# Decoder block with ALiBi attention, long convolution and top-two experts

A Trainium2 kernel in raw Bass, and a series of changes to it. Each change is traced through the code, then its result is given.

The kernel runs three phases on one core: attention over all batches, a convolution over products of context features, and a routed expert MLP. In the attention phase each engine has its own program, and `steps` walks the batches while the 16 heads of a batch are taken in the order of `HEADS`. For each head TensorE writes scores to PSUM, VectorE adds the `alibi` tile and finds the maximum, ScalarE takes exponentials and their sums, and TensorE transposes the probabilities and multiplies by `v`; meanwhile the engines prepare the next batch's normalised rows, projections and stacked `q_stack` and `k_stack`. Four `alibi` tiles are reused in rotation, scores and probabilities are double-buffered, and `ps_proj` is shared by the projections and the transposes of `xn` and `o_norm`. Counting semaphores such as `alibi_ready`, `max_ready`, `probs_ready` and `xt_kept` order every hand-over between engines.

## The inputs

The reference program's inputs, by name, type and shape:

~~~text
x: float32 [16, 256, 512]
ctx_2048: float32 [16, 256, 512]
L0_attn_Wq: float32 [512, 512]
L0_attn_bq: float32 [512]
L0_attn_Wk: float32 [512, 512]
L0_attn_bk: float32 [512]
L0_attn_Wv: float32 [512, 512]
L0_attn_bv: float32 [512]
L0_attn_Wo: float32 [512, 512]
L0_attn_bo: float32 [512]
L0_attn_slopes: float32 [16]
L0_xattn_ssm_kernel: float32 [32, 512]
L0_xattn_D: float32 [32]
L0_ffn_router_gate: float32 [8, 512]
L0_ffn_expert_gate_up: float32 [8, 512, 512]
L0_ffn_expert_down: float32 [8, 256, 512]
~~~

## The kernel

This version passes the check below. Parts that the changes do not touch are left out, as marked.

~~~python
from contextlib import ExitStack
import concourse.bass as bass
from concourse import mybir
F32 = mybir.dt.float32
F32R = mybir.dt.float32r
BF16 = mybir.dt.bfloat16
I32 = mybir.dt.int32
U32 = mybir.dt.uint32
ALU = mybir.AluOpType
ACT = mybir.ActivationFunctionType
AX_X = mybir.AxisListType.X
P = 128
EPS = 1e-5
ds = bass.ds
RSQRT_MAGIC = 1597463007.0
NEWTON_STEPS = 3
RSTD_OPS = 1 + 4 * NEWTON_STEPS
def wait_apart(engine, semaphore, value, passed):
    engine.wait_ge(semaphore, value)
    engine.sem_inc(passed, 1)
def reciprocal_sqrt(pool, out, variance, var_eps, scratch, step, count, done, passed):
    pool.tensor_scalar(var_eps, variance, EPS, None, ALU.add).then_inc(step, 1)
    wait_apart(pool, step, count + 1, passed)
    pool.tensor_scalar(out.bitcast(I32), var_eps.bitcast(I32), -0.5, RSQRT_MAGIC, ALU.mult, ALU.add).then_inc(step, 1)
    n = 2
    for i in range(NEWTON_STEPS):
        wait_apart(pool, step, count + n, passed)
        pool.tensor_tensor(scratch, var_eps, out, ALU.mult).then_inc(step, 1)
        wait_apart(pool, step, count + (n + 1), passed)
        pool.tensor_tensor(scratch, scratch, out, ALU.mult).then_inc(step, 1)
        wait_apart(pool, step, count + (n + 2), passed)
        pool.tensor_scalar(scratch, scratch, -0.5, 1.5, ALU.mult, ALU.add).then_inc(step, 1)
        wait_apart(pool, step, count + (n + 3), passed)
        last = pool.tensor_tensor(out, out, scratch, ALU.mult)
        n += 4
# ... lines 36 to 38 left out
def build_decoder(nc, x, ctx_t, wq_t, bq, wk_t, bk, wv_t, bv, wo_t, bo, slopes,
                  ssm_kernel, ssm_d, router_t, gate_up, down, out):
    B, T, E = x.shape
    H = slopes.shape[0]
    DH = E // H
    TT = T // P
    EC = E // P
    NT = B * TT
    HPC = P // DH
    Q_SCALE = DH ** -0.5
    SH = ssm_kernel.shape[0]
    SD = T // SH
    NE = router_t.shape[1]
    FI = down.shape[1]
# ... lines 53 to 55 left out
    with ExitStack() as whole:
        def sem(name):
            return whole.enter_context(nc.semaphore(name))
        def sbuf(name, shape, dt=F32, scope=whole):
            return scope.enter_context(nc.sbuf_tensor(name, shape, dt))
        def psum(name, shape, scope):
            return scope.enter_context(nc.psum_tensor(name, shape, F32))
# ... lines 63 to 66 left out
        all_moments = sbuf("all_moments", [P, NT, 2])
        all_rstd = sbuf("all_rstd", [P, NT])
        var_eps = sbuf("var_eps", [P, NT])
        newton = sbuf("newton", [P, NT])
        xn = sbuf("xn", [P, TT, E])
        kernel_pad = nc.dram_tensor("kernel_pad", [SH, P + E], F32)
        N_TOK = B * T
        TOP = 2
        N_TILES = TOP * N_TOK // P + NE
        META = 8
        ID, SCORE, EXPERT = 0, 1, 3
        ROW = E + META
        NO_TOKEN = 1.0e6
        sorted_rows = nc.dram_tensor("sorted_rows", [N_TILES * P, ROW], F32)
        expert_out = nc.dram_tensor("expert_out", [TOP * N_TOK, E], F32)
        with ExitStack() as scope:
            def sb(name, shape, dt=F32):
                return sbuf(name, shape, dt, scope)
            ALIBI_BUFS = 4
            stats = sb("stats", [P, TT, 6])
            moments = sb("moments", [P, TT, 2])
            rstd = sb("rstd", [P, TT])
            wq = sb("wq", [P, EC, E])
            wk = sb("wk", [P, EC, E])
            wv = sb("wv", [P, EC, E])
            wo = sb("wo", [P, EC, E])
            bq_col = sb("bq_col", [P, EC])
            bk_col = sb("bk_col", [P, EC])
            bv_row = sb("bv_row", [P, E])
            bo_row = sb("bo_row", [P, E])
            slope_row = sb("slope_row", [P, H])
            slope_scaled = sb("slope_scaled", [P, H])
            dist_i = sb("dist_i", [P, T + P], I32)
            dist = sb("dist", [P, T + P])
            dist_neg = sb("dist_neg", [P, T + P])
            alibi = [sb(f"alibi{i}", [P, T + P]) for i in range(ALIBI_BUFS)]
            kernel_row = sb("kernel_row", [SH, P + E])
# ... lines 104 to 161 left out
            o_kept = sem("o_kept")
            def after(k, par):
                return (k, 1) if par == 0 else (k + 1, 0)
            def before(k, par):
                return (k, 0) if par == 1 else (k - 1, 1)
            def batch(k, par):
                return k * 2 + par
            def head(k, par, h):
                return k * (2 * H) + (par * H + h)
            HEADS = [c * HPC + r for r in range(HPC) for c in range(EC)]
            STACK_LOADS = 6 * 16
            def is_first(k, par, h=0):
                return isinstance(k, int) and k == 0 and par == 0 and h < 2
            def steps(eng, emit):
                emit(0, 0, False, True)
                with eng.Fori(0, B // 2 - 1) as k:
                    emit(k, 1, True, True)
                    emit(k + 1, 0, True, True)
                emit(B // 2 - 1, 1, True, False)
            block = scope.enter_context(nc.Block())
            @block.sync
            def _(sp):
                def load_x(first, n, loaded):
                    sp.dma_start(x_res[:, first * TT:(first + n) * TT, :],
                                 x_tiles[:, first * TT:(first + n) * TT, :]).then_inc(loaded, 16)
                load_x(0, 1, x_load[0])
                for w, src in ((wq, wq_t), (wk, wk_t), (wv, wv_t)):
                    sp.dma_start(w[:], src.rearrange("(c p) f -> p c f", p=P)).then_inc(wqkv_load, 16)
                load_x(1, 1, x_load[1])
                sp.dma_start(wo[:], wo_t.rearrange("(c p) f -> p c f", p=P)).then_inc(wo_load, 16)
                load_x(2, B // 2 - 2, x_rest_load)
                load_x(B // 2, B // 2, x_rest_load)
                sp.wait_ge(free_row_step, 2)
                sp.dma_start(sorted_rows.rearrange("(k p) c -> p k c", p=P),
                             free_row[:].unsqueeze(1).to_broadcast([P, N_TILES, ROW])).then_inc(free_rows_store, 16)
                sp.wait_ge(kernel_ready, 3)
                sp.dma_start(kernel_pad[:, :], kernel_row[:]).then_inc(kernel_store, 16)
                sp.wait_ge(kernel_store, 16)
                sp.wait_ge(free_rows_store, 16)
            @block.gpsimd
            def _(pool):
                for dst, src in ((bq_col, bq), (bk_col, bk)):
                    pool.dma_start(dst[:], src).then_inc(small_load, 16)
                for dst, src in ((bv_row, bv), (bo_row, bo), (slope_row, slopes)):
                    pool.dma_start(dst[:], src.partition_broadcast(P)).then_inc(small_load, 16)
                pool.dma_start(d_col[:], ssm_d.rearrange("(h o) -> h o", o=1)).then_inc(small_load, 16)
                pool.dma_start(kernel_row[:, P:], ssm_kernel).then_inc(small_load, 16)
                pool.memset(ident[:], 0.0).then_inc(consts, 1)
                pool.wait_ge(consts, 1)
                pool.affine_select(out=ident[:], in_=ident[:], compare_op=ALU.not_equal, fill=1.0, base=0,
                                   pattern=[[-1, P]], channel_multiplier=1).then_inc(consts, 1)
                pool.iota(dist_i[:], pattern=[[-1, T + P]], base=P, channel_multiplier=1).then_inc(consts, 1)
                pool.memset(kernel_row[:, 0:P], 0.0).then_inc(kernel_ready, 1)
                pool.memset(free_row[:], 0.0).then_inc(free_row_step, 1)
                pool.wait_ge(free_row_step, 1)
                pool.memset(free_row[:, E + ID:E + ID + 1], NO_TOKEN).then_inc(free_row_step, 1)
                def rstd_of(k, par):
                    wait_apart(pool, moments_ready, batch(k, par) * TT + TT, passed)
                    reciprocal_sqrt(pool, rstd[:], moments[:, :, 1], var_eps[:, 0:TT], newton[:, 0:TT], rstd_step,
                                    batch(k, par) * RSTD_OPS, rstd_ready, passed)
                def add_output_bias(k, par):
                    b = batch(k, par)
                    pool.wait_ge(small_load, 16 * 7)
                    wait_apart(pool, xn_ready, b * TT + TT, passed)
                    for tt in range(TT):
                        tile = x_res[:, ds(b * TT + tt, 1), :].rearrange("p o e -> p (o e)")
                        pool.tensor_tensor(tile, tile, bo_row[:], ALU.add).then_inc(bias_added, 1)
                def stack(k, par, r, q_part):
                    b = batch(k, par)
                    wait_apart(pool, q_kept if q_part else k_kept, b * (2 * EC) + 2 * EC, passed)
                    if not is_first(k, par):
                        wait_apart(pool, scores_ready, head(k, par, r * EC) + EC - H, passed)
                    to, parts = (q_stack, (q_hi, q_lo, q_hi)) if q_part else (k_stack, (k_hi, k_hi, k_lo))
                    for n, part in enumerate(parts):
                        pool.dma_start(to[n * DH:n * DH + DH, r, :, :], part[r * DH:r * DH + DH, :, :])\
                            .then_inc(stack_load[r], 16)
                STACK_ORDER = [(0, True), (1, True), (0, False), (1, False), (2, True), (2, False), (3, True), (3, False)]
                rstd_of(0, 0)
                add_output_bias(0, 0)
                for r, q_part in STACK_ORDER:
                    stack(0, 0, r, q_part)
                def step(k, par, has_before, has_after):
                    for i in range(H):
                        if has_after and i == 1:
                            rstd_of(*after(k, par))
                        if has_after and i == 5:
                            add_output_bias(*after(k, par))
                        if has_after and i >= H - 8:
                            stack(*after(k, par), *STACK_ORDER[i - (H - 8)])
                steps(pool, step)
            @block.tensor
            def _(pe):
                def x_transposes(k, par, bank_read, read):
                    b = batch(k, par)
                    pe.wait_ge(xn_ready, b * TT + TT)
                    for half in range(2):
                        if bank_read is not None:
                            pe.wait_ge(bank_read, read + half)
                        for c in range(2):
                            for tt in range(TT):
                                e = 2 * half + c
                                last = pe.transpose(ps_proj[:, half, c * T + tt * P:c * T + tt * P + P],
                                                    xn[:, tt, e * P:e * P + P], ident[:])
                        last.then_inc(xt_done, 1)
                def q_or_k(k, par, half, w, done):
                    b = batch(k, par)
                    if w is wq:
                        pe.wait_ge(xt_kept, b * 2 + 2)
                    else:
                        pe.wait_ge(q_kept, b * (2 * EC) + (4 * half + 4))
                    for c in range(2):
                        f = 2 * half + c
# ... lines 274 to 277 left out
                def v_rows(k, par, tt):
                    pe.wait_ge(k_kept, batch(k, par) * (2 * EC) + (4 * tt + 4))
                    for e in range(EC):
                        last = pe.matmul(ps_proj[:, tt, :], xn_t[:, e, tt * P:tt * P + P], wv[:, e, :],
                                         start=(e == 0), stop=(e == EC - 1))
                    last.then_inc(v_done, 1)
                def o_transposes(k, par, v_read):
                    pe.wait_ge(o_kept, batch(k, par) * TT + TT)
                    for half in range(2):
                        if v_read is not None:
                            pe.wait_ge(v_kept, v_read + half)
                        for c in range(2):
                            for tt in range(TT):
                                e = 2 * half + c
                                last = pe.transpose(ps_proj[:, half, c * T + tt * P:c * T + tt * P + P],
                                                    o_norm[:, tt, e * P:e * P + P], ident[:])
                        last.then_inc(ot_done, 1)
                def output_rows(k, par, tt):
                    pe.wait_ge(ot_kept, batch(k, par) * 2 + 2)
                    for e in range(EC):
                        last = pe.matmul(ps_proj[:, tt, :], o_t[:, e, tt * P:tt * P + P], wo[:, e, :],
                                         start=(e == 0), stop=(e == EC - 1))
                    last.then_inc(wo_done, 1)
                def scores(k, par, h):
                    b = batch(k, par)
                    r, c = h // EC, h % EC
                    if c == 0:
                        pe.wait_ge(stack_load[r], b * STACK_LOADS + STACK_LOADS)
                    if not is_first(k, par, h):
                        pe.wait_ge(max_ready, head(k, par, h) - 1)
                    for tt in range(TT):
                        last = pe.matmul(ps_scores[h % 2][:, tt, :], q_stack[:, r, c, tt * P:tt * P + P],
                                         k_stack[:, r, c, :], start=True, stop=True)
                    last.then_inc(scores_ready, 1)
                def probs_transposes(k, par, h):
                    pe.wait_ge(probs_ready, head(k, par, h) + 1)
                    if not is_first(k, par, h):
                        pe.wait_ge(probs_t_kept[h % 2], batch(k, par) * (H // 2) + h // 2)
                    for jt in range(TT):
                        for tt in range(TT):
# ... lines 318 to 322 left out
                    if h == 0:
                        pe.wait_ge(v_kept, b * TT + TT)
                        if not is_first(k, par):
                            pe.wait_ge(o_kept, b * TT)
                    pe.wait_ge(probs_t_kept[h % 2], b * (H // 2) + (h // 2 + 1))
                    features = slice(HEADS[h] * DH, HEADS[h] * DH + DH)
                    for tt in range(TT):
                        for jt in range(TT):
                            last = pe.matmul(ps_o[:, tt, features], probs_t[h % 2][:, jt, tt * P:tt * P + P],
                                             v[par][:, jt, features], start=(jt == 0), stop=(jt == TT - 1))
                    last.then_inc(pv_ready, 1)
                def step(k, par, has_before, has_after):
                    b, prev, nxt = batch(k, par), before(k, par), after(k, par)
                    for h in range(H):
                        if h + 2 < H:
                            scores(k, par, h + 2)
                        elif has_after:
                            scores(*nxt, h + 2 - H)
                        if has_before and h == 1:
                            o_transposes(*prev, b * TT + 1)
                        if has_before and h in (2, 3):
                            output_rows(*prev, h - 2)
                        if has_after and h == 4:
                            if has_before:
                                x_transposes(*nxt, x1_ready, b * TT - TT + 1)
                            else:
                                x_transposes(*nxt, v_kept, 1)
                        if has_after and h in (5, 6):
                            q_or_k(*nxt, h - 5, wq, q_done)
                        if has_after and h in (7, 8):
                            q_or_k(*nxt, h - 7, wk, k_done)
                        if has_after and h in (9, 10):
                            v_rows(*nxt, h - 9)
                        probs_transposes(k, par, h)
                        if h:
                            pv(k, par, h - 1)
                        elif has_before:
                            pv(*prev, H - 1)
                pe.wait_ge(consts, 2)
                x_transposes(0, 0, None, 0)
                pe.wait_ge(wqkv_load, 48)
# ... lines 364 to 378 left out
            def _(dve):
# ... lines 380 to 388 left out
                def token_moments(k, par):
                    wait_apart(dve, stats_ready, batch(k, par) * TT + TT, passed)
                    for tt in range(TT):
                        dve.bn_aggr(moments[:, tt, :], stats[:, tt, :]).then_inc(moments_ready, 1)
                def normalise(k, par, tt):
                    dve.wait_ge(rstd_ready, batch(k, par) + 1)
                    dve.tensor_scalar(xn[:, tt, :], tile_of(k, par, tt), moments[:, tt, 0:1], rstd[:, tt:tt + 1],
                                      ALU.subtract, ALU.mult).then_inc(xn_ready, 1)
                def keep_q(k, par, half):
                    n = batch(k, par) * (2 * EC) + half * 4
                    dve.wait_ge(q_done, batch(k, par) * 2 + (half + 1))
                    if half == 0 and not is_first(k, par):
                        for r in range(HPC):
                            dve.wait_ge(stack_load[r], batch(k, par) * STACK_LOADS)
                    for c in range(2):
                        f = 2 * half + c
                        dve.tensor_scalar(q_hi[:, f, :], ps_proj[:, half, c * T:c * T + T], bq_col[:, f:f + 1], None,
                                          ALU.add).then_inc(q_kept, 1)
                    for c in range(2):
                        f = 2 * half + c
                        dve.wait_ge(q_kept, n + (1 + c))
                        dve.scalar_tensor_tensor(q_lo[:, f, :], ps_proj[:, half, c * T:c * T + T], bq_col[:, f:f + 1],
                                                 q_hi[:, f, :], ALU.add, ALU.subtract).then_inc(q_kept, 1)
                def keep_k_lo(k, par, half):
                    n = batch(k, par) * (2 * EC) + half * 4
                    for c in range(2):
                        f = 2 * half + c
                        dve.wait_ge(k_kept, n + (2 + c))
                        dve.scalar_tensor_tensor(k_lo[:, f, :], ps_proj[:, half, c * T:c * T + T], bk_col[:, f:f + 1],
                                                 k_hi[:, f, :], ALU.add, ALU.subtract).then_inc(k_kept, 1)
                def keep_v(k, par, tt):
                    dve.wait_ge(v_done, batch(k, par) * TT + (tt + 1))
                    dve.tensor_tensor(v[par][:, tt, :], ps_proj[:, tt, :], bv_row[:], ALU.add).then_inc(v_kept, 1)
                def score_max(k, par, h):
                    g = head(k, par, h)
                    if not is_first(k, par, h):
                        dve.wait_ge(probs_ready, g - 1)
                    dve.wait_ge(alibi_ready, g + 1)
                    wait_apart(dve, scores_ready, g + 1, passed)
                    for tt in range(TT):
                        last = dve.tensor_tensor_reduce(neg_scores[h % 2][:, tt, :], ps_scores[h % 2][:, tt, :],
                                                        alibi[h % ALIBI_BUFS][:, P - P * tt:P - P * tt + T], -Q_SCALE, 3e38,
                                                        ALU.add, ALU.min, neg_max[par][:, h, tt:tt + 1])
                    last.then_inc(max_ready, 1)
                def keep_probs_t(k, par, h):
                    g = head(k, par, h)
                    dve.wait_ge(probs_t_ready, g + 1)
                    if not is_first(k, par, h):
                        dve.wait_ge(pv_ready, g - 1)
                    dve.tensor_copy(probs_t[h % 2][:], ps_probs_t[h % 2][:]).then_inc(probs_t_kept[h % 2], 1)
                def keep_o(k, par):
                    b = batch(k, par)
                    dve.wait_ge(pv_ready, b * H + H)
                    dve.reciprocal(inv_sum[:], row_sum[par][:]).then_inc(inv_ready, 1)
                    dve.wait_ge(inv_ready, b + 1)
                    for tt in range(TT):
                        dve.tensor_tensor(o_norm[:, tt, :].rearrange("p (h d) -> p h d", d=DH),
                                          ps_o[:, tt, :].rearrange("p (h d) -> p h d", d=DH),
                                          inv_sum[:, tt, :].unsqueeze(2).to_broadcast([P, H, DH]),
                                          ALU.mult).then_inc(o_kept, 1)
                def add_attention(k, par, tt):
                    b = batch(k, par)
# ... lines 451 to 454 left out
                def x1_statistics(k, par):
                    b = batch(k, par)
                    dve.wait_ge(x1_ready, b * TT + TT)
                    for tt in range(TT):
                        dve.bn_stats(all_stats[:, ds(b * TT + tt, 1), :].rearrange("p o s -> p (o s)"),
                                     tile_of(k, par, tt)).then_inc(x1_stats, 1)
                def step(k, par, has_before, has_after):
                    prev, nxt = before(k, par), after(k, par)
                    for h in range(H):
                        if h == 0 and has_before:
                            keep_probs_t(*prev, H - 1)
                        if h and (h - 1) % 2:
                            keep_probs_t(k, par, h - 1)
                        if h + 1 < H:
                            score_max(k, par, h + 1)
                        elif has_after:
                            score_max(*nxt, 0)
                        if has_before and h == 0:
                            keep_o(*prev)
                        if has_before and h in (3, 4):
                            add_attention(*prev, h - 3)
                        if has_before and h == 12:
                            x1_statistics(*prev)
                        if has_after:
                            if h == 0:
                                token_stats(*nxt)
                                token_moments(*nxt)
                            if h in (2, 3):
                                normalise(*nxt, h - 2)
                            if h in (6, 7):
                                keep_q(*nxt, h - 6)
                            if h in (8, 9):
                                keep_k_lo(*nxt, h - 8)
                            if h in (10, 11):
                                keep_v(*nxt, h - 10)
# ... lines 490 to 494 left out
                dve.wait_ge(small_load, 16 * 7)
                dve.tensor_copy(dist[:], dist_i[:]).then_inc(alibi_step, 1)
                dve.wait_ge(alibi_step, 1)
                dve.tensor_scalar(dist_neg[:], dist[:], -1.0, None, ALU.mult).then_inc(alibi_step, 1)
                dve.wait_ge(alibi_step, 2)
                dve.tensor_tensor(dist_neg[:], dist_neg[:], dist[:], ALU.min).then_inc(alibi_step, 1)
                dve.tensor_scalar(slope_scaled[:], slope_row[:], 1 / Q_SCALE, None, ALU.mult).then_inc(alibi_step, 1)
                dve.tensor_tensor(kernel_row[:, P:P + 1], kernel_row[:, P:P + 1], d_col[:],
                                  ALU.add).then_inc(kernel_ready, 2)
# ... lines 504 to 518 left out
            def _(act):
                def keep_xt(k, par):
                    for half in range(2):
                        act.wait_ge(xt_done, batch(k, par) * 2 + (half + 1))
                        act.activation(xn_t[:, 2 * half:2 * half + 2, :], ps_proj[:, half, :], ACT.Copy)\
                            .then_inc(xt_kept, 1)
                def keep_k_hi(k, par, half):
                    act.wait_ge(k_done, batch(k, par) * 2 + (half + 1))
                    if half == 0 and not is_first(k, par):
                        for r in range(HPC):
                            act.wait_ge(stack_load[r], batch(k, par) * STACK_LOADS)
                    if half:
                        act.wait_ge(k_kept, batch(k, par) * (2 * EC) + 4)
                    for c in range(2):
                        f = 2 * half + c
                        act.activation(k_hi[:, f, :], ps_proj[:, half, c * T:c * T + T], ACT.Identity,
                                       bias=bk_col[:, f:f + 1]).then_inc(k_kept, 1)
                def keep_ot(k, par):
                    for half in range(2):
                        act.wait_ge(ot_done, batch(k, par) * 2 + (half + 1))
                        act.activation(o_t[:, 2 * half:2 * half + 2, :], ps_proj[:, half, :], ACT.Copy)\
                            .then_inc(ot_kept, 1)
                def head_alibi(k, par, i):
                    if not (isinstance(k, int) and k == 0 and par == 0 and i < ALIBI_BUFS):
                        act.wait_ge(max_ready, head(k, par, i) + (1 - ALIBI_BUFS))
                    act.activation(alibi[i % ALIBI_BUFS][:], dist_neg[:], ACT.Copy,
                                   scale=slope_scaled[:, HEADS[i]:HEADS[i] + 1]).then_inc(alibi_ready, 1)
                def exponentials(k, par, h):
                    g = head(k, par, h)
                    act.wait_ge(max_ready, g + 1)
                    if not is_first(k, par, h):
                        act.wait_ge(probs_t_ready, g - 1)
                    for tt in range(TT):
                        last = act.activation(probs[h % 2][:, tt, :], neg_scores[h % 2][:, tt, :], ACT.Exp,
                                              bias=neg_max[par][:, h, tt:tt + 1], scale=-1.0,
                                              accum_out=row_sum[par][:, tt, HEADS[h]:HEADS[h] + 1])
                    last.then_inc(probs_ready, 1)
                def keep_probs_t(k, par, h):
                    g = head(k, par, h)
                    act.wait_ge(probs_t_ready, g + 1)
                    if not is_first(k, par, h):
                        act.wait_ge(pv_ready, g - 1)
                    act.activation(probs_t[h % 2][:], ps_probs_t[h % 2][:], ACT.Copy).then_inc(probs_t_kept[h % 2], 1)
                def step(k, par, has_before, has_after):
                    prev, nxt = before(k, par), after(k, par)
                    for h in range(H):
                        if h and (h - 1) % 2 == 0:
                            keep_probs_t(k, par, h - 1)
                        if h + 1 < H:
                            exponentials(k, par, h + 1)
                        elif has_after:
                            exponentials(*nxt, 0)
                        if h + 3 < H:
                            head_alibi(k, par, h + 3)
                        elif has_after:
                            head_alibi(*nxt, h + 3 - H)
                        if has_before and h == 1:
                            keep_ot(*prev)
                        if has_after and h == 4:
                            keep_xt(*nxt)
                        if has_after and h in (8, 9):
                            keep_k_hi(*nxt, h - 8)
                keep_xt(0, 0)
                act.wait_ge(small_load, 16 * 7)
                act.wait_ge(alibi_step, 4)
                for i in range(3):
                    head_alibi(0, 0, i)
                for half in range(2):
                    keep_k_hi(0, 0, half)
                exponentials(0, 0, 0)
                steps(act, step)
                keep_ot(B // 2 - 1, 1)
        GB = B // 2
        GT = GB * TT
        PAIRS = SD * (SD + 1) // 2
        TAP_BUFS = 4
        def pair_segments():
            segments = [(0, 0, 0, SD)]
            for d in range(1, SD // 2):
                segments += [(d * SD, 0, d, SD - d), (d * SD + SD - d, SD - d, 0, d)]
            return segments + [(SD // 2 * SD, 0, SD // 2, SD // 2)]
        with ExitStack() as scope:
            def sb(name, shape, dt=F32):
                return sbuf(name, shape, dt, scope)
            ctx_g = sb("ctx_g", [P, EC, GB * T])
# ... lines 604 to 625 left out
            Z_START, XT_DONE_START = 1, 1
            def by_head(tile):
                return tile[:, :, :].rearrange("p m (b s i) -> p m b s i", b=GB, s=SH)
# ... lines 629 to 634 left out
            @block.sync
            def _(sp):
                for g in range(2):
                    if g:
                        sp.wait_ge(pairs_ready, SH)
                    sp.dma_start(ctx_g[:], ctx_view[:, :, g * GB * T:(g + 1) * GB * T]).then_inc(ctx_load, 16)
                    with sp.Fori(0, SH // TAP_BUFS) as k:
                        for r in range(TAP_BUFS):
                            sp.wait_ge(y_ready, k * TAP_BUFS + (g * SH + r + 1 - TAP_BUFS + Y_START))
                            sp.dma_start(taps[r][:], skewed[ds(k * TAP_BUFS + r, 1), :, :].rearrange("o p c -> p (o c)"))\
                                .then_inc(tap_load[r], 16)
            @block.gpsimd
            def _(pool):
                pool.wait_ge(x1_moments, NT)
                reciprocal_sqrt(pool, all_rstd[:], all_moments[:, :, 1], var_eps[:], newton[:], c_rstd_step, 0, c_rstd, passed)
                for g in range(2):
                    pool.wait_ge(ctx_load, 16 * g + 16)
                    with pool.Fori(0, SH // 2) as k:
                        for par in range(2):
                            pool.wait_ge(y_ready, k * 2 + (g * SH + par + 1 - 2 + Y_START))
                            for col, i, j, n in pair_segments():
                                last = pool.tensor_tensor(pairs[par][:, :, :, col:col + n],
                                                          head_of(ctx_g, k * 2 + par, i, n),
                                                          head_of(ctx_g, k * 2 + par, j, n), ALU.mult)
                            last.then_inc(pairs_ready, 1)
            @block.tensor
            def _(pe):
                pe.sem_inc(y_ready, Y_START)
                pe.sem_inc(c_xt_done, XT_DONE_START)
                def x_transposes(g, k, par):
                    n = k * 2 + (par + g * GB)
                    pe.wait_ge(c_xn, n * TT + TT)
                    pe.wait_ge(c_xt_kept, n + (1 - 2 + XT_START))
                    for c in range(EC):
                        for tt in range(TT):
                            last = pe.transpose(ps_y[par][:, c, tt * P:tt * P + P], xn[:, tt, c * P:c * P + P], ident[:])
                    last.then_inc(c_xt_done, 1)
                def convolve(g, k, r):
                    h = k * TAP_BUFS + (r + g * SH)
                    par = r % 2
                    pe.wait_ge(pairs_ready, h + 1)
                    pe.wait_ge(tap_load[r], k * 16 + (g * (SH // TAP_BUFS) * 16 + 16))
                    pe.wait_ge(prods_ready, h + (1 - 2 + PRODS_START))
                    for lc in range(EC):
                        for mc in range(lc + 1):
                            block_cols = (lc - mc) * P
                            last = pe.matmul(ps_y[par][:, lc, 0:GB * PAIRS], taps[r][:, block_cols:block_cols + P],
                                             pairs[par][:, mc, :, :], start=(mc == 0), stop=(mc == lc))
                    last.then_inc(y_ready, 1)
                for g in range(2):
                    if g:
                        pe.wait_ge(x2_ready, GT + X2_START)
                    with pe.Fori(0, GB // 2) as k:
                        for par in range(2):
                            x_transposes(g, k, par)
                    pe.wait_ge(c_xt_kept, (g + 1) * GB + XT_START)
                    with pe.Fori(0, SH // TAP_BUFS) as k:
                        for r in range(TAP_BUFS):
                            convolve(g, k, r)
                    pe.wait_ge(z_ready, (g + 1) * SH + Z_START)
                    for t in range(GT):
                        bank = ps_y[t % 8 // EC][:, t % EC, :]
                        pe.wait_ge(x2_ready, g * GT + t + 1 - 8 + X2_START)
                        for c in range(EC):
                            last = pe.transpose(bank[:, c * P:c * P + P], q_g[:, c, t * P:t * P + P], ident[:])
                        last.then_inc(zt_done, 1)
            @block.scalar
            def _(act):
                act.sem_inc(c_xt_kept, XT_START)
                for g in range(2):
                    with act.Fori(0, GB // 2) as k:
                        for par in range(2):
                            n = k * 2 + (par + g * GB)
                            act.wait_ge(c_xt_done, n + 1 + XT_DONE_START)
                            if g:
                                act.wait_ge(zt_done, GT)
                            act.activation(q_g[:, :, ds(k * (2 * T) + par * T, T)], ps_y[par][:, :, 0:T], ACT.Copy)\
                                .then_inc(c_xt_kept, 1)
            @block.vector
            def _(dve):
# ... lines 715 to 719 left out
                def normalise(g, k):
                    n = k + g * GB
                    dve.wait_ge(c_xt_done, n + XT_DONE_START)
                    for tt in range(TT):
                        t = n * TT + tt
                        dve.tensor_scalar(xn[:, tt, :], row(x_res, t), all_moments[:, ds(t, 1), 0], all_rstd[:, ds(t, 1)],
                                          ALU.subtract, ALU.mult).then_inc(c_xn, 1)
                def read_out(g, k, par):
                    h, own = k * 2 + (par + g * SH), k * 2 + par
# ... lines 729 to 741 left out
                    last.then_inc(prods_ready, 1)
                    wait_apart(dve, prods_ready, h + (1 + PRODS_START), passed)
                    dve.tensor_reduce(head_of(q_g, own, 0, SD), prods[:], AX_X, ALU.add).then_inc(z_ready, 1)
                for t in range(NT):
# ... lines 746 to 765 left out
        XROW_BUFS = 4
        RING = 4
        FC = FI // P
        LANES = NT * TOP
        assert NE == 8 and N_TILES % RING == 0 and NT % XROW_BUFS == 0
        with ExitStack() as scope:
            def sb(name, shape, dt=F32):
                return sbuf(name, shape, dt, scope)
# ... lines 774 to 778 left out
            srow = [sb(f"srow{i}", [P, ROW]) for i in range(RING)]
            def sb_in(part, name, shape, dt=F32):
                return sbuf(name, shape, dt, part)
            with ExitStack() as routing:
# ... lines 783 to 864 left out
            NT_START, TOP_START, HIDDEN_START, DOWN_START, Y_START = 2, 2, 2, 2, 2
            ST_START, META_START = RING, RING
            KEPT_START = 1
            y_view = expert_out.rearrange("(s t p) e -> p s t e", s=TOP, p=P)
            PAIR = 2
            Y_BUFS = 8
            N_PAIRS = NT // PAIR
# ... lines 872 to 888 left out
            def tile_no(kk, r):
                return kk * RING + r
            block = scope.enter_context(nc.Block())
            @block.sync
            def _(sp):
                sp.dma_start(w_router[:], router_t.rearrange("(c p) n -> p c n", p=P)).then_inc(router_load, 16)
                for e in range(NE):
                    sp.dma_start(w_gu[:, e, :, :], gate_up[e].rearrange("(c p) g f -> p c (g f)", p=P)).then_inc(w_load, 16)
                    sp.dma_start(w_down[:, e, :, :], down[e].rearrange("(c p) n -> p c n", p=P)).then_inc(w_load, 16)
                for r in range(XROW_BUFS):
                    sp.wait_ge(scattered[r], NT // XROW_BUFS * TOP * 16)
                with sp.Fori(0, N_TILES // RING) as kk:
                    for r in range(RING):
                        sp.wait_ge(st_done, tile_no(kk, r) + 1 - RING + ST_START)
                        sp.wait_ge(meta_ready, tile_no(kk, r) + 1 - RING + META_START)
                        sp.dma_start(srow[r][:], sorted_rows[ds(tile_no(kk, r) * P, P), :]).then_inc(row_load[r], 16)
                for r in range(RING):
                    sp.wait_ge(y_scattered[r], N_TILES // RING * 16)
                for t in range(N_PAIRS):
                    if t >= Y_BUFS:
                        sp.wait_ge(y_added, (t - Y_BUFS) * TOP + TOP)
                        sp.wait_ge(y_load[t % Y_BUFS], t // Y_BUFS * TOP * 16)
                    for s in range(TOP):
                        sp.dma_start(y_in[t % Y_BUFS][:, s, :, :], y_view[:, s, t * PAIR:t * PAIR + PAIR, :])\
                          .then_inc(y_load[t % Y_BUFS], 16)
            @block.gpsimd
            def _(pool):
                reciprocal_sqrt(pool, all_rstd[:], all_moments[:, :, 1], var_eps[:], newton[:], m_rstd_step, 0, m_rstd,
                                passed)
                pool.iota(token_i[:], pattern=[[P, NT]], base=0, channel_multiplier=1).then_inc(m_consts, 1)
                pool.iota(expert_iota_i[:], pattern=[[1, NE]], base=0, channel_multiplier=0).then_inc(m_consts, 1)
                pool.iota(tile_iota_i[:], pattern=[[1, N_TILES]], base=0, channel_multiplier=0).then_inc(m_consts, 1)
                pool.memset(ones_b[:], 1.0).then_inc(m_consts, 1)
                pool.memset(ones_f[:], 1.0).then_inc(m_consts, 1)
                pool.memset(meta[:], 0.0).then_inc(m_consts, 1)
                pool.wait_ge(m_consts, 6)
                pool.affine_select(out=before_b[:], in_=ones_b[:], compare_op=ALU.is_gt, fill=0.0, base=0,
                                   pattern=[[1, P]], channel_multiplier=-1).then_inc(m_consts, 1)
                with pool.Fori(0, NT // XROW_BUFS) as k:
                    for r in range(XROW_BUFS):
                        wait_apart(pool, xrow_ready, k * XROW_BUFS + (r + 1), passed)
                        for s in range(TOP):
                            pool.indirect_dma_start(
                                out=sorted_rows[:, :], out_offset=bass.IndirectOffsetOnAxis(ap=dest[r][:, s:s + 1], axis=0),
                                in_=xrow[r][:], in_offset=None, bounds_check=N_TILES * P - 1,
                                oob_is_err=False).then_inc(scattered[r], 16)
                with pool.Fori(0, N_TILES // RING) as kk:
                    for r in range(RING):
                        n = tile_no(kk, r)
                        pool.wait_ge(y_ready, n + 1 + Y_START)
                        wait_apart(pool, meta_ready, n + 1 + META_START, passed)
                        pool.indirect_dma_start(
                            out=expert_out[:, :], out_offset=bass.IndirectOffsetOnAxis(ap=back[r][:, 0:1], axis=0),
                            in_=y_row[r][:], in_offset=None, bounds_check=TOP * N_TOK - 1,
                            oob_is_err=False).then_inc(y_scattered[r], 16)
# ... lines 944 to 1186 left out
def kernel(x, ctx_2048, L0_attn_Wq, L0_attn_bq, L0_attn_Wk, L0_attn_bk, L0_attn_Wv, L0_attn_bv,
# ... lines 1188 to 1192 left out
    B, T, E = x.shape
# ... lines 1194 to 1209 left out
    for name, a in laid_out.items():
        a = np.ascontiguousarray(a)
        arrays[f"in_{name}"] = a
        args.append(nc.dram_tensor(f"in_{name}", a.shape, mybir.dt.from_np(a.dtype), kind="ExternalInput").ap())
    args.append(nc.dram_tensor("out", (B, T, E), F32, kind="ExternalOutput").ap())
# ... lines 1215 to 1218 left out
~~~

## The check

Each version is built for the chip and then run in the instruction-level simulator with its race detector on. The run must end, and the outputs must be finite and agree with the reference within bounds. A version can fail by a data race (a PSUM bank conflict among them), a semaphore race, a deadlock, NaN or inf, wrong values, a read of memory that it has not written, or a refusal by the build. The simulator fills memory that was never written with NaN and refuses most reads of bytes that still belong to an earlier tile.

## Change 1, to the kernel above

This one passes the check and is taken as given; a later change starts from it.

~~~diff
--- before.py
+++ after.py
@@ -226,6 +226,11 @@
                     for tt in range(TT):
                         tile = x_res[:, ds(b * TT + tt, 1), :].rearrange("p o e -> p (o e)")
                         pool.tensor_tensor(tile, tile, bo_row[:], ALU.add).then_inc(bias_added, 1)
+                def head_alibi(k, par, i):
+                    if not (isinstance(k, int) and k == 0 and par == 0 and i < ALIBI_BUFS):
+                        wait_apart(pool, max_ready, head(k, par, i) + (1 - ALIBI_BUFS), passed)
+                    pool.tensor_scalar(alibi[i % ALIBI_BUFS][:], dist_neg[:], slope_scaled[:, HEADS[i]:HEADS[i] + 1], None,
+                                       ALU.mult).then_inc(alibi_ready, 1)
                 def stack(k, par, r, q_part):
                     b = batch(k, par)
                     wait_apart(pool, q_kept if q_part else k_kept, b * (2 * EC) + 2 * EC, passed)
~~~

## Change 2, on top of change 1

~~~diff
--- before.py
+++ after.py
@@ -242,11 +242,18 @@
                             .then_inc(stack_load[r], 16)
                 STACK_ORDER = [(0, True), (1, True), (0, False), (1, False), (2, True), (2, False), (3, True), (3, False)]
                 rstd_of(0, 0)
+                pool.wait_ge(alibi_step, 4)
+                for i in range(2):
+                    head_alibi(0, 0, i)
                 add_output_bias(0, 0)
                 for r, q_part in STACK_ORDER:
                     stack(0, 0, r, q_part)
                 def step(k, par, has_before, has_after):
                     for i in range(H):
+                        if i + 2 < H:
+                            head_alibi(k, par, i + 2)
+                        elif has_after:
+                            head_alibi(*after(k, par), i + 2 - H)
                         if has_after and i == 1:
                             rstd_of(*after(k, par))
                         if has_after and i == 5:
@@ -543,11 +550,6 @@
                         act.wait_ge(ot_done, batch(k, par) * 2 + (half + 1))
                         act.activation(o_t[:, 2 * half:2 * half + 2, :], ps_proj[:, half, :], ACT.Copy)\
                             .then_inc(ot_kept, 1)
-                def head_alibi(k, par, i):
-                    if not (isinstance(k, int) and k == 0 and par == 0 and i < ALIBI_BUFS):
-                        act.wait_ge(max_ready, head(k, par, i) + (1 - ALIBI_BUFS))
-                    act.activation(alibi[i % ALIBI_BUFS][:], dist_neg[:], ACT.Copy,
-                                   scale=slope_scaled[:, HEADS[i]:HEADS[i] + 1]).then_inc(alibi_ready, 1)
                 def exponentials(k, par, h):
                     g = head(k, par, h)
                     act.wait_ge(max_ready, g + 1)
@@ -573,10 +575,6 @@
                             exponentials(k, par, h + 1)
                         elif has_after:
                             exponentials(*nxt, 0)
-                        if h + 3 < H:
-                            head_alibi(k, par, h + 3)
-                        elif has_after:
-                            head_alibi(*nxt, h + 3 - H)
                         if has_before and h == 1:
                             keep_ot(*prev)
                         if has_after and h == 4:
@@ -585,9 +583,6 @@
                             keep_k_hi(*nxt, h - 8)
                 keep_xt(0, 0)
                 act.wait_ge(small_load, 16 * 7)
-                act.wait_ge(alibi_step, 4)
-                for i in range(3):
-                    head_alibi(0, 0, i)
                 for half in range(2):
                     keep_k_hi(0, 0, half)
                 exponentials(0, 0, 0)
~~~

The change moves the production of the `alibi` tiles from ScalarE to GpSimd, which starts with two heads and then runs two heads ahead. Two things are to be checked: whether GpSimd's in-order waits in `head_alibi`, `rstd_of`, `add_output_bias` and `stack` can always be satisfied, and whether `dist_neg`, `slope_scaled` and the reused `alibi` buffer are ready before each write.

Iteration `i` of batch b first issues head i + 2 and waits for `max_ready` 16b + i - 1, so for `score_max` of head i - 2, whose tile was issued four iterations before. `rstd_of` at `i == 1` needs `token_moments`, which VectorE issues at `h == 0` behind head 1; that tile predates the batch's first iteration. `add_output_bias` at `i == 5` needs `normalise` at `h == 3`, behind head 4 from iteration 2. For `stack`, `q_kept` at `i == 8` needs `h == 7`, behind head 8 from iteration 6; `k_kept` at `i == 10` needs `h == 9`, behind head 10 from iteration 8; `scores_ready` at `i == 14` needs `scores` of head 15, which waits for head 13 from iteration 11. Every wait looks back, so all are met.

`pool.wait_ge(alibi_step, 4)` precedes the first call; the four increments cover both writes of `dist_neg` and the write of `slope_scaled`. Head g reuses the tile of head g - 4, because 16 is a multiple of 4. Its wait, `max_ready` at g - 3, counts that head's `score_max`, which had itself waited for `alibi_ready` g - 3. Read and earlier write both precede the rewrite, and GpSimd alone now issues the tiles.

Verdict: it passes the check.

Result: the version passed the check.

## Change 3, on top of change 2

~~~diff
--- before.py
+++ after.py
@@ -82,7 +82,7 @@
         with ExitStack() as scope:
             def sb(name, shape, dt=F32):
                 return sbuf(name, shape, dt, scope)
-            ALIBI_BUFS = 4
+            ALIBI_BUFS = 3
             stats = sb("stats", [P, TT, 6])
             moments = sb("moments", [P, TT, 2])
             rstd = sb("rstd", [P, TT])
~~~

The change lowers `ALIBI_BUFS` from 4 to 3, so the heads share three `alibi` tiles and the waits shift accordingly. Two things are to be checked: whether `score_max` has finished with `alibi[i % ALIBI_BUFS]` before `head_alibi` rewrites it, within a batch and across batches, and whether the `max_ready` value GpSimd waits for can always be reached.

Head g now waits for `max_ready` g - 2, which means `score_max` has finished heads up to g - 3. Within a batch the earlier user of `alibi[i % ALIBI_BUFS]` is head i - 3, exactly the head named. The index restarts with every batch, though, and 16 is 5 * 3 + 1: head 15 uses `alibi[0]`, and so does head 0 of the next batch.

At the first crossing GpSimd issues head 15 in iteration 13 and head 0 of batch 1 (g = 16) in iteration 14. The latter waits for `max_ready` 14, so for heads up to 13, whereas head 15 is finished only at 16. The `stack` call between them waits for `k_kept` and for `scores_ready` 12, which say nothing of head 15's tile. The rewrite of `alibi[0]` is ordered behind neither head 15's write nor its read: a data race, and on a chip head 15 can be scored with head 0's slope.

As to reach, iteration `i` asks for 16b + i, so for head i - 1, whose tile was issued three iterations before. That count arrives, so the program runs on into the race.

Verdict: it fails with a data race.

Result: the version failed with a data race.

~~~text
RaceCondition: Single-core race (core 0)
WRITE(alibi0) without proper synchronization with prior op WRITE(alibi0) which is Pool instruction #105, but this WRITE is only synchronized with Pool instructions through #97.
Prior Instruction I-296 :  PL TensorScalarPtr out=[dt.float32@alibi0_set:[[384, 128], [1, 384]]] in=[dt.float32@dist_neg_set:[[384, 128], [1, 384]], dt.float32@slope_scaled_set+15:[[16, 128], [1, 1]]] op0=AluOpType.mult reverse0=False op1=AluOpType.bypass reverse1=False apply_transpose=False is_tensor_scalar_addr=False is_scalar_tensor_tensor=False is_tensor_tensor_scan=False negate_second_output=False  update:S[alibi_ready]++1
[cut]
~~~

## Change 4, on top of change 2

~~~diff
--- before.py
+++ after.py
@@ -258,8 +258,6 @@
                             rstd_of(*after(k, par))
                         if has_after and i == 5:
                             add_output_bias(*after(k, par))
-                        if has_after and i >= H - 8:
-                            stack(*after(k, par), *STACK_ORDER[i - (H - 8)])
                 steps(pool, step)
             @block.tensor
             def _(pe):
@@ -350,11 +348,11 @@
                             scores(k, par, h + 2)
                         elif has_after:
                             scores(*nxt, h + 2 - H)
-                        if has_before and h == 1:
+                        if has_before and h == 2:
                             o_transposes(*prev, b * TT + 1)
-                        if has_before and h in (2, 3):
-                            output_rows(*prev, h - 2)
-                        if has_after and h == 4:
+                        if has_before and h in (3, 4):
+                            output_rows(*prev, h - 3)
+                        if has_after and h == 6:
                             if has_before:
                                 x_transposes(*nxt, x1_ready, b * TT - TT + 1)
                             else:
~~~

The change removes the `stack` calls from GpSimd's `step` and moves `o_transposes`, `output_rows` and `x_transposes` to later heads in TensorE's `step`. Two things are to be checked: whether `stack_load[r]` reaches the value `scores` waits for in every batch, and whether the users of `ps_proj` keep an order that the other engines' waits allow.

Each `stack` call issues three DMAs of 16, and two calls per `r` make 96. The eight calls that remain before `steps(pool, step)` bring each `stack_load[r]` to 96. `scores` for head 0 of batch 1, which TensorE calls at `h == 14`, waits for 96 + 96 = 192, and the calls that supplied the second 96 are gone. That wait is a fault, but a late one.

For `ps_proj`, TensorE still calls `q_or_k(*nxt, h - 5, wq, q_done)` at `h in (5, 6)`, while `x_transposes` for that batch now stands at `h == 6`. In `step` for batch 0, `h == 5` runs `pe.wait_ge(xt_kept, b * 2 + 2)` with b = 1, so it asks for 4; batch 0 left 2. The next increment comes from `keep_xt(*nxt)`, where ScalarE waits at its `h == 4` for `xt_done` 3. That count is 2, and its third increment belongs to the `x_transposes` behind TensorE's own wait.

TensorE waits for ScalarE, and ScalarE waits for TensorE. VectorE then lacks head 5's `probs_t_ready`, and GpSimd lacks `max_ready`. Since `h == 5` precedes `h == 14`, this deadlock comes first.

Verdict: it deadlocks.

Result: the version deadlocked.

~~~text
DeadlockException: Deadlock detected!
simulate(): machine quiescent with 39 timeline(s) still parked — deadlock:
  core 0 I-2171: parked on SemWait { wait: SyncWait { sync_type: semaphore, id: 140, ant_name: Some("probs_t_ready"), wait_mode: sem_ge_imm, wait_value: Some(6), wait_reg: None }, receive_overhead_ns: 11 }
  core 0 I-246: parked on SemWait { wait: SyncWait { sync_type: semaphore, id: 138, ant_name: Some("max_ready"), wait_mode: sem_ge_imm, wait_value: Some(8), wait_reg: None }, receive_overhead_ns: 8 }
  core 0 I-3045: parked on SemWait { wait: SyncWait { sync_type: semaphore, id: 124, ant_name: Some("xt_done"), wait_mode: sem_ge_imm, wait_value: Some(3), wait_reg: None }, receive_overhead_ns: 8 }
[cut]
~~~
